# A change to a kernel

A Trainium2 kernel in Tile for eight cores. Each change is traced through the code before it is run; then its result is given, and at the end why.

## The inputs

From the reference program:

~~~python
kernel_name = 'mk_adj_seq_d1_adj_r2_ac45ef'
_drawn_inputs = setup_float32
def setup_float32(seed: int=0):
    np.random.seed(seed)
    _w = jnp.asarray
    def _rec_inputs():
        import jax
        import jax.numpy as jnp
        _gk = jax.random.key(0)
        x = -0.0005207 + 1.001 * jax.random.normal(jax.random.fold_in(_gk, 1), (8, 2048, 128), jnp.float32)
        _w = (1.0 + jnp.arange(2048, dtype=jnp.float32)) ** (-0.5)
        _w = _w / _w.mean()
        _pij = jnp.clip(0.000976562 * _w[:, None] * _w[None, :], 0.0, 1.0)
        _a = jax.random.uniform(jax.random.fold_in(_gk, 2), (8, 2048, 2048)) < _pij
        _a = jnp.logical_or(_a, jnp.eye(2048, dtype=bool))
        _af = _a.astype(jnp.float32)
        _af = _af * jax.random.uniform(jax.random.fold_in(_gk, 3), (8, 2048, 2048), jnp.float32, 0.05, 1)
        adj = _af
        return (x, adj)
    x, adj = _rec_inputs()
    def _L0_gnn_setup():
        import jax, jax.numpy as jnp
        import numpy as np
        ALPHA = 0.2
        key = jax.random.key(0)
        ks = jax.random.split(key, 6)
        B, N, F_IN, F_OUT = (4, 2048, 128, 128)
        return {'input': jax.random.normal(ks[0], (B, N, F_IN), dtype=jnp.float32), 'adj': jax.random.uniform(ks[1], (B, N, N), dtype=jnp.float32), 'W': jax.random.normal(ks[2], (F_IN, F_OUT), dtype=jnp.float32) * (np.sqrt(2.0) / np.sqrt(F_IN)), 'a1': jax.random.normal(ks[3], (F_OUT, 1), dtype=jnp.float32) * 0.1, 'a2': jax.random.normal(ks[4], (F_OUT, 1), dtype=jnp.float32) * 0.1, 'bias': jax.random.normal(ks[5], (N, F_OUT), dtype=jnp.float32) * 0.02}
    _L0_gnn_all = _L0_gnn_setup()
    _L0_gnn_in = {k: v for k, v in _L0_gnn_all.items() if k in ('W', 'a1', 'a2', 'bias')}
    del _L0_gnn_all
    return {'x': x, 'adj': adj, 'L0_gnn_W': _L0_gnn_in['W'], 'L0_gnn_a1': _L0_gnn_in['a1'], 'L0_gnn_a2': _L0_gnn_in['a2'], 'L0_gnn_bias': _L0_gnn_in['bias']}
def setup_float32(seed=0):
    import zlib
    import numpy as np
    out = dict(_drawn_inputs(seed))
    spreads = {}
    factors = {'L0_gnn_a1': 3.197, 'L0_gnn_a2': 2.793, 'L0_gnn_bias': 2.837}
    for name, (base, spread) in spreads.items():
        noise = np.random.default_rng([zlib.crc32(name.encode()), seed]).standard_normal(out[name].shape)
        drawn = base * np.exp(spread * noise) if base else spread * noise
        out[name] = jnp.asarray(drawn.astype(out[name].dtype))
    for name, factor in factors.items():
        out[name] = (out[name] * factor).astype(out[name].dtype)
    return out
def setup_inputs():
    return {k: jnp.asarray(v).astype(jnp.bfloat16) for k, v in setup_float32(0).items()}
~~~

## The kernel

This version passes the check below.

~~~python
from contextlib import ExitStack
from concourse import mybir, bass
from concourse.masks import make_identity
from concourse.replica_groups import get_cc_xor_peer_info
B, N, F = 8, 2048, 128
P = 128
NT = N // P
NC, CW = 4, 512
BF = mybir.dt.bfloat16
FH = mybir.dt.float16
F32 = mybir.dt.float32
ACT = mybir.ActivationFunctionType
ALU = mybir.AluOpType
AX = mybir.AxisListType
ET = mybir.EngineType
SW = 256
SLAB = "RRTTTTTT"
ADD = "DPDMMPMPMMPMPMDP"
XHAT = "ADAADADDDDDDDDDD"
ORDER = ("u0 u1 u3 u4 u7 p0 u2 u5 p1 p2 u6 u9 r0 p3 r1 r2 p4 u8 u13 r3 p5 u10 r4 p6 u15 r5 p7 u11 p8 u12 p9 r6 r7 p10 r8 "
         "p11 p12 r9 u14 p13 c0 r10 r11 p14 r12 r13 p15 r14")
POOL = "a1 a1 m3 m4 a5 m6 a5 m9 a7 m8 a7 a10 a10 m11 a12 a12 m13 a15 a15"
GATE = {4: 1, 5: 5, 6: 8, 7: 11}
UBUFS = 7
def input_shard_spec():
    return {
        "x": (("core_a", "core_b", "hbm"), None, None),
        "adj": (("core_a", "core_b", "hbm"), None, None),
    }
def kernel(tc, ins, outs):
    nc = tc.nc
    x, adj = ins["x"], ins["adj"]
    W, a1, a2, bias = ins["L0_gnn_W"], ins["L0_gnn_a1"], ins["L0_gnn_a2"], ins["L0_gnn_bias"]
    out = outs[0]
    with ExitStack() as stack:
        cpool = stack.enter_context(tc.sbuf_pool(name="const", bufs=1))
        epool = stack.enter_context(tc.sbuf_pool(name="ework", bufs=UBUFS))
        wpool = stack.enter_context(tc.sbuf_pool(name="work", bufs=3))
        spool = stack.enter_context(tc.sbuf_pool(name="small", bufs=4))
        yps = stack.enter_context(tc.psum_pool(name="yps", bufs=1))
        aps = stack.enter_context(tc.psum_pool(name="aps", bufs=2))
        xT = cpool.tile([P, N], BF, name="xT")
        xj = cpool.tile([P, NT, F], BF, name="xj")
        Wsb = cpool.tile([P, F], BF, name="Wsb")
        a12 = cpool.tile([P, 2], BF, name="a12")
        bi = cpool.tile([P, NT, F], BF, name="bi")
        adj_v = adj[0].rearrange("(t p) j -> p t j", p=P)
        slabs = [cpool.tile([P, NT * SW], BF, name=f"adj{k}") for k in range(N // SW)]
        def load_slab(k):
            if SLAB[k] == "R":
                return [nc.sync.dma_start(out=slabs[k][:].rearrange("p (t w) -> p t w", w=SW), in_=adj_v[:, :, SW * k:SW * (k + 1)])]
            return [nc.sync.dma_start_transpose(out=slabs[k][:, N * h:N * h + N], in_=adj[0][:, SW * k + P * h:SW * k + P * h + P])
                    for h in range(2)]
        nc.sync.dma_start(out=Wsb[:], in_=W[:, :])
        nc.sync.dma_start_transpose(out=xT[:], in_=x[0])
        nc.scalar.dma_start(out=a12[:, 0:1], in_=a1[:, :])
        nc.scalar.dma_start(out=a12[:, 1:2], in_=a2[:, :])
        ident = cpool.tile([P, P], BF, name="ident")
        make_identity(nc, ident[:])
        f08 = cpool.tile([P, N], FH, name="f08")
        f02 = cpool.tile([P, N], FH, name="f02")
        f2 = cpool.tile([P, NT], F32, name="f2")
        f2n = cpool.tile([P, NT], F32, name="f2n")
        wz = cpool.tile([P, 512], BF, name="wz")
        Z = cpool.tile([P, NT], F32, name="Z")
        wact = cpool.tile([P, 1], F32, name="wact")
        WT = cpool.tile([P, F], BF, name="WT")
        wsp = cpool.tile([P, 2, 2], BF, name="wsp")
        yT = cpool.tile([P, N], BF, name="yT")
        every = cpool.tile([P, B, NT * F], BF, name="every")
        sync_on = lambda d, m: tc.add_manual_dep(
            d.ins, m.ins.name, mybir.DependencyInfo(mybir.DependencyClass.Sync, mybir.DependencyReason.DATA), reason="pace the loads")
        with tc.manual_schedule(engines={ET.PE, ET.DVE, ET.Activation, ET.Pool, ET.SP}):
            for k in range(N // SW):
                if k not in GATE:
                    load_slab(k)
            nc.vector.memset(wz[:], 0.0)
            nc.scalar.activation(out=wact[:], in_=wz[:, 0:1], func=ACT.Exp)
            warm = aps.tile([P, 512], F32, name="warm", tag="aT")
            def warm_mm(n, w=512):
                for _ in range(n):
                    nc.tensor.matmul(warm[:, 0:w], lhsT=wz[:, 0:P], rhs=wz[:, 0:w], start=True, stop=True)
            warm_mm(4)
            wt_ps = yps.tile([P, F], BF, name="wt_ps", tag="y0")
            nc.tensor.transpose(wt_ps[:], Wsb[:], ident[:])
            warm_mm(1)
            nc.vector.tensor_copy(out=WT[:], in_=wt_ps[:])
            wa_ps = yps.tile([P, 2], F32, name="wa_ps", tag="y1")
            nc.tensor.matmul(wa_ps[:], lhsT=WT[:], rhs=a12[:], start=True, stop=True)
            warm_mm(4)
            nc.vector.tensor_copy(out=wsp[:, :, 0], in_=wa_ps[:])
            nc.vector.tensor_tensor(out=wsp[:, :, 1], in0=wa_ps[:], in1=wsp[:, :, 0], op=ALU.subtract)
            f2_ps = aps.tile([P, NT, 2], F32, name="f2_ps", tag="aT")
            f1_ps = [yps.tile([P, 512], F32, name=f"f1_{c}", tag=f"y{(c + 2) % 4}") for c in range(4)]
            for c in range(4):
                for h in range(2):
                    nc.tensor.matmul(f1_ps[c][:], lhsT=wsp[:, 0, h:h + 1].to_broadcast([P, P]), rhs=xT[:, 512 * c:512 * c + 512],
                                     start=(h == 0), stop=(h == 1))
                if c == 1:
                    for jt in range(NT):
                        nc.tensor.matmul(f2_ps[:, jt, :], lhsT=xT[:, P * jt:P * jt + P], rhs=wsp[:, 1, :], start=True, stop=True)
            def evac(eng, dst, c, scale):
                if eng is nc.vector:
                    eng.tensor_scalar(out=dst[:, 512 * c:512 * c + 512], in0=f1_ps[c][:], scalar1=scale, scalar2=None, op0=ALU.mult)
                else:
                    eng.activation(out=dst[:, 512 * c:512 * c + 512], in_=f1_ps[c][:], func=ACT.Copy, scale=scale)
            evac(nc.vector, f08, 0, 0.8)
            evac(nc.scalar, f08, 1, 0.8)
            nc.vector.tensor_reduce(out=f2[:], in_=f2_ps[:], axis=AX.X, op=ALU.add)
            nc.vector.tensor_scalar(out=f2n[:], in0=f2[:], scalar1=-0.8, scalar2=None, op0=ALU.mult)
            evac(nc.vector, f08, 2, 0.8)
            evac(nc.scalar, f08, 3, 0.8)
            for c in range(4):
                evac(nc.scalar, f02, c, 0.2)
            xj_ps = aps.tile([P, NT, F], BF, name="xj_ps", tag="aT")
            for jt in range(NT):
                nc.tensor.transpose(xj_ps[:, jt, :], xT[:, P * jt:P * jt + P], ident[:])
            nc.scalar.copy(out=xj[:], in_=xj_ps[:])
            us, ss, aTs, Pts, xhs, halves = {}, {}, {}, {}, {}, {}
            def st_u(jt):
                u = us[jt] = epool.tile([P, N], FH, name="u")
                nc.vector.tensor_scalar(out=u[:], in0=f08[:], scalar1=f2n[:, jt:jt + 1], scalar2=f2[:, jt:jt + 1],
                                        op0=ALU.max, op1=ALU.add)
                if ADD[jt] == "D":
                    nc.vector.tensor_tensor(out=u[:], in0=u[:], in1=f02[:], op=ALU.add)
            def st_a(jt):
                h = halves[jt] = halves.get(jt, -1) + 1
                sl = slice(1024 * h, 1024 * h + 1024)
                nc.gpsimd.tensor_tensor(out=us[jt][:, sl], in0=us[jt][:, sl], in1=f02[:, sl], op=ALU.add)
            def st_dma(jt):
                nc.gpsimd.dma_start(out=us[jt][:], in_=f02[:], accum_op=ALU.add)
            def st_t(jt):
                k, o = P * jt // SW, P * jt % SW
                if SLAB[k] == "T":
                    aTs[jt] = slabs[k][:, N * (jt % 2):N * (jt % 2) + N]
                    return
                aT = aps.tile([P, N], BF, name="aT", tag="aT")
                for t in range(NT):
                    nc.tensor.transpose(aT[:, t * P:(t + 1) * P], slabs[k][:, SW * t + o:SW * t + o + P], ident[:])
                aTs[jt] = aT[:]
            def st_m(jt):
                s = ss[jt] = wpool.tile([P, N], FH, name="s")
                m = nc.vector.tensor_tensor(out=s[:], in0=aTs[jt], in1=us[jt][:], op=ALU.mult)
                for k, after in GATE.items():
                    if after == jt:
                        for d in load_slab(k):
                            sync_on(d, m)
                if jt == max(GATE.values()):
                    d = nc.sync.dma_start(out=bi[:].rearrange("p (c k) f -> p c (k f)", c=4),
                                          in_=bias[:, :].rearrange("(c p k) f -> p c (k f)", c=4, k=4))
                    sync_on(d, m)
            def st_e(jt):
                Pt = Pts[jt] = wpool.tile([P, N], BF, name="Pt", bufs=4)
                nc.scalar.activation(out=Pt[:], in_=ss[jt][:], func=ACT.Exp, accum_out=Z[:, jt:jt + 1])
            def st_r(jt):
                rz = spool.tile([P, 1], F32, name="rz")
                nc.vector.reciprocal(out=rz[:], in_=Z[:, jt:jt + 1])
                xh = xhs[jt] = spool.tile([P, F], BF, name="xh")
                if XHAT[jt] == "D":
                    nc.vector.tensor_scalar(out=xh[:], in0=xj[:, jt, :], scalar1=rz[:], scalar2=None, op0=ALU.mult)
                else:
                    nc.scalar.activation(out=xh[:], in_=xj[:, jt, :], func=ACT.Copy, scale=rz[:])
            y = [yps.tile([P, 512], F32, name=f"y{c}", tag=f"y{c}") for c in range(4)]
            def st_y(jt):
                for c in range(4):
                    nc.tensor.matmul(y[c][:], lhsT=xhs[jt][:], rhs=Pts[jt][:, 512 * c:512 * c + 512],
                                     start=(jt == 0), stop=(jt == NT - 1))
            pool_order = POOL.split()
            cc = None
            st_t(0)
            for tok in ORDER.split():
                op, k = tok[0], int(tok[1:])
                if op == "u":
                    st_u(k)
                elif op == "p":
                    if k + 1 < NT:
                        st_t(k + 1)
                    st_m(k)
                    st_e(k)
                elif op == "c":
                    assert not pool_order
                    cc = stack.enter_context(tc.collective(replica_groups=[list(range(8))], shared_outs=[every[:]], sems=2 * NC))
                else:
                    st_r(k)
                    st_y(k)
                while pool_order and int(pool_order[0][1:]) in us:
                    pt = pool_order.pop(0)
                    if pt[0] == "a":
                        st_a(int(pt[1:]))
                    else:
                        st_dma(int(pt[1:]))
            o_ps = [aps.tile([P, 2, 512], F32, name=f"o_ps{h}", tag="aT") for h in range(2)]
            for c in range(4):
                o = o_ps[c // 2][:, c % 2, :]
                nc.tensor.matmul(o, lhsT=ident[:], rhs=bi[:, 4 * c:4 * c + 4, :], start=True, stop=False, skip_group_check=True)
                for k in range(4):
                    nc.tensor.matmul(o[:, k * P:(k + 1) * P], lhsT=xT[:, 512 * c + k:512 * c + 512:4], rhs=ident[:],
                                     start=False, stop=False, skip_group_check=True)
            st_r(NT - 1)
            st_y(NT - 1)
            def copy(c, dst, src):
                if c % 2 == 0:
                    nc.scalar.copy(out=dst, in_=src)
                else:
                    nc.vector.tensor_copy(out=dst, in_=src)
            def rows(c):
                o = o_ps[c // 2][:, c % 2, :]
                for k in range(4):
                    nc.tensor.matmul(o[:, k * P:(k + 1) * P], lhsT=yT[:, 512 * c + k:512 * c + 512:4], rhs=Wsb[:],
                                     start=False, stop=(k == 3), skip_group_check=True)
            for c in range(2):
                copy(c, yT[:, 512 * c:512 * c + 512], y[c][:])
            for c in range(4):
                rows(c)
                if c < 2:
                    copy(c, yT[:, 512 * (c + 2):512 * (c + 2) + 512], y[c + 2][:])
                copy(c, every[:, 0, 512 * c:512 * c + 512], o_ps[c // 2][:, c % 2, :])
        out_v = out.rearrange("b (c p k) f -> p c b (k f)", c=4, k=4)
        for arm in tc.SwitchCoreId([ET.Pool, ET.SP], n=128):
            rank = arm.logical % 8
            info = {r: get_cc_xor_peer_info(arm.logical - rank + r, r) for r in range(1, 8)}
            near = [r for r in range(1, 8) if bin(info[r].peer_dma_mask).count("1") == 16]
            far = [r for r in range(1, 8) if r not in near]
            if rank:
                to = info[rank]
                for c in range(NC):
                    sl = slice(CW * c, CW * c + CW)
                    cc.remote_dma(every[:, rank, sl], every[:, 0, sl], remote_sem=cc.sems[c + (NC if rank in far else 0)],
                                  pid=to.peer_pid, routing_id=to.peer_routing_id, dma_engine_mask=to.peer_dma_mask)
            else:
                assert near == [1, 2, 3]
                cc.wait_entry_barrier(synchronizes=[])
                nc.sync.dma_start(out=out_v[:, :, 0, :], in_=every[:, 0, :].rearrange("p (c w) -> p c w", c=4))
                for g, (lo, hi) in enumerate([(1, 4), (4, 8)]):
                    n = sum(bin(info[r].peer_dma_mask).count("1") for r in range(lo, hi))
                    for c in range(NC):
                        sl = slice(CW * c, CW * c + CW)
                        cc.wait_inc(cc.sems[NC * g + c], n, acquire=[every[:, lo:hi, sl]])
                        nc.sync.dma_start(out=out_v[:, c, lo:hi, :], in_=every[:, lo:hi, sl])
~~~

## The check

Each version is built for the chip and then run in the instruction-level simulator with its race detector on. The run must end, and the outputs must be finite and agree with the reference within bounds. A version can fail by a data race, a semaphore race, a deadlock, NaN or inf, wrong values, a read of memory that it has not written, or a refusal by the build. The simulator fills memory that was never written with NaN and refuses most reads of bytes that still belong to an earlier tile. Tile gives a tile its slot at its first write; tiles of one tag take their slots in the order in which the code first writes them, while other ready work may be reordered; a deadlock over slots is found when the kernel is built. The race detector takes semaphore waits and drains, with what follows from them, as order. Queue order serves between TensorE's matmuls and transposes, except in the row-tile case below; on another engine it does not order a compute instruction's write after an earlier compute instruction's read, whatever the distance. It also counts as data races, when nothing orders them, two engines on one PSUM bank and 32-partition quadrant, reads included; two matmuls from different row tiles of one tiling mode into one bank and quadrant; and two Pool instructions in which different Q7 cores both read or both write the same 16 partitions, the cores being counted from each operand's start partition. A wait on an engine's compute instruction covers its earlier compute instructions. Most reads of SBUF or PSUM bytes last written under another tensor's name are refused, padding included.

## Change 1, to the kernel above

~~~diff
--- before.py
+++ after.py
@@ -13,20 +13,62 @@
 ALU = mybir.AluOpType
 AX = mybir.AxisListType
 ET = mybir.EngineType
-SW = 256
-SLAB = "RRTTTTTT"
-ADD = "DPDMMPMPMMPMPMDP"
-XHAT = "ADAADADDDDDDDDDD"
-ORDER = ("u0 u1 u3 u4 u7 p0 u2 u5 p1 p2 u6 u9 r0 p3 r1 r2 p4 u8 u13 r3 p5 u10 r4 p6 u15 r5 p7 u11 p8 u12 p9 r6 r7 p10 r8 "
-         "p11 p12 r9 u14 p13 c0 r10 r11 p14 r12 r13 p15 r14")
-POOL = "a1 a1 m3 m4 a5 m6 a5 m9 a7 m8 a7 a10 a10 m11 a12 a12 m13 a15 a15"
-GATE = {4: 1, 5: 5, 6: 8, 7: 11}
+KIND = "TRTTRTTTTTTTTTTT"
+ADD = "DPMPPMPMPDPMPPDP"
+XHAT = "ADAAAAADDDADDDDD"
+ORDER = ("u0 u3 t1 u2 u1 p0 p1 u5 u8 t4 r0 u4 u6 p2 p3 p4 u7 r1 u13 r2 r3 p5 u10 r4 p6 u11 p7 r5 p8 u9 u12 r6 p9 r7 r8 "
+         "p10 p11 r9 u15 p12 r10 p13 u14 p14 r11 r12 p15 r13 r14 r15")
+POOL = "a1 a1 a3 m2 a3 a4 a4 m5 a8 a6 a6 m7 a8 a10 m11 a10 a13 a12 a12 a13 a15 a15"
+GATE = [-1, -1, -1, -1, -1, 0, 2, 2, 5, 5, 7, 7, 8, 8, 11]
+BIAS_AFTER = 8
 UBUFS = 7
+Z_LO, Z_HI, F_MAX = 1e-25, 1e25, 30000.0
 def input_shard_spec():
     return {
         "x": (("core_a", "core_b", "hbm"), None, None),
         "adj": (("core_a", "core_b", "hbm"), None, None),
     }
+def safe_y(nc, epool, wpool, spool, yps, ops, adj_sb, KIND, col, block, xT, xj, wsp, f2, ident, take_y):
+    H = N // 2
+    f1 = [epool.tile([P, H], F32, name=f"f1f{h}", tag="u") for h in range(2)]
+    for c in range(4):
+        ps = yps.tile([P, 512], F32, name="f1g", tag=f"y{c}")
+        for h in range(2):
+            nc.tensor.matmul(ps[:], lhsT=wsp[:, 0, h:h + 1].to_broadcast([P, P]), rhs=xT[:, 512 * c:512 * c + 512],
+                             start=(h == 0), stop=(h == 1))
+        nc.vector.tensor_copy(out=f1[c // 2][:, 512 * (c % 2):512 * (c % 2) + 512], in_=ps[:])
+    y = [yps.tile([P, 512], F32, name=f"yf{c}", tag=f"y{c}") for c in range(4)]
+    for jt in range(NT):
+        j = col[jt]
+        m = spool.tile([P, 4], F32, name="m")
+        z = spool.tile([P, 4], F32, name="zf")
+        s, Pt = [], wpool.tile([P, N], BF, name="Pf", tag="Pt", bufs=4)
+        for h in range(2):
+            e = epool.tile([P, H], F32, name="ef", tag="u")
+            nc.vector.tensor_scalar(out=e[:], in0=f1[h][:], scalar1=f2[:, j:j + 1], scalar2=None, op0=ALU.add)
+            nc.vector.scalar_tensor_tensor(out=e[:], in0=e[:], scalar=0.2, in1=e[:], op0=ALU.mult, op1=ALU.max)
+            if KIND[jt] == "T":
+                a = adj_sb[jt][:, H * h:H * h + H]
+            else:
+                ps = ops.tile([P, H], BF, name="aTf", tag="o3")
+                for t in range(8):
+                    nc.tensor.transpose(ps[:, t * P:(t + 1) * P], block(jt, 8 * h + t), ident[:])
+                a = ps[:]
+            nc.vector.tensor_tensor(out=e[:], in0=a, in1=e[:], op=ALU.mult)
+            nc.vector.tensor_reduce(out=m[:, h:h + 1], in_=e[:], axis=AX.X, op=ALU.max)
+            s.append(e)
+        nc.vector.tensor_tensor(out=m[:, 2:3], in0=m[:, 0:1], in1=m[:, 1:2], op=ALU.max)
+        nc.vector.tensor_scalar(out=m[:, 3:4], in0=m[:, 2:3], scalar1=-1.0, scalar2=None, op0=ALU.mult)
+        for h in range(2):
+            nc.scalar.activation(out=Pt[:, H * h:H * h + H], in_=s[h][:], func=ACT.Exp, bias=m[:, 3:4], accum_out=z[:, h:h + 1])
+        nc.vector.tensor_tensor(out=z[:, 2:3], in0=z[:, 0:1], in1=z[:, 1:2], op=ALU.add)
+        nc.vector.reciprocal(out=z[:, 3:4], in_=z[:, 2:3])
+        xh = spool.tile([P, F], BF, name="xf", tag="xh")
+        nc.vector.tensor_scalar(out=xh[:], in0=xj[:, j, :], scalar1=z[:, 3:4], scalar2=None, op0=ALU.mult)
+        for c in range(4):
+            nc.tensor.matmul(y[c][:], lhsT=xh[:], rhs=Pt[:, 512 * c:512 * c + 512], start=(jt == 0), stop=(jt == NT - 1))
+    for c in range(4):
+        take_y(c, y)
 def kernel(tc, ins, outs):
     nc = tc.nc
     x, adj = ins["x"], ins["adj"]
@@ -38,28 +80,43 @@
         wpool = stack.enter_context(tc.sbuf_pool(name="work", bufs=3))
         spool = stack.enter_context(tc.sbuf_pool(name="small", bufs=4))
         yps = stack.enter_context(tc.psum_pool(name="yps", bufs=1))
-        aps = stack.enter_context(tc.psum_pool(name="aps", bufs=2))
+        psum = stack.enter_context(ExitStack())
+        aps = psum.enter_context(tc.psum_pool(name="aps", bufs=2))
         xT = cpool.tile([P, N], BF, name="xT")
         xj = cpool.tile([P, NT, F], BF, name="xj")
         Wsb = cpool.tile([P, F], BF, name="Wsb")
         a12 = cpool.tile([P, 2], BF, name="a12")
         bi = cpool.tile([P, NT, F], BF, name="bi")
         adj_v = adj[0].rearrange("(t p) j -> p t j", p=P)
-        slabs = [cpool.tile([P, NT * SW], BF, name=f"adj{k}") for k in range(N // SW)]
-        def load_slab(k):
-            if SLAB[k] == "R":
-                return [nc.sync.dma_start(out=slabs[k][:].rearrange("p (t w) -> p t w", w=SW), in_=adj_v[:, :, SW * k:SW * (k + 1)])]
-            return [nc.sync.dma_start_transpose(out=slabs[k][:, N * h:N * h + N], in_=adj[0][:, SW * k + P * h:SW * k + P * h + P])
-                    for h in range(2)]
+        loads, col = [], {}
+        for k in range(NT):
+            last = next((l for l in reversed(loads) if l[0] == "R"), None)
+            if KIND[k] == "R" and last is not None and len(last[1]) == 1:
+                last[1].append(k)
+                continue
+            loads.append((KIND[k], [k], sum(1 if l[0] == "T" else 2 for l in loads)))
+        adj_sb = {}
+        for i, (kind, tiles, c0) in enumerate(loads):
+            tl = cpool.tile([P, N * len(tiles)], BF, name=f"adj{i}")
+            for h, k in enumerate(tiles):
+                adj_sb[k], col[k] = tl, c0 + h
+        def load(i):
+            kind, tiles, c0 = loads[i]
+            src = adj[0][:, P * c0:P * (c0 + len(tiles))]
+            dst = adj_sb[tiles[0]]
+            if kind == "T":
+                return nc.sync.dma_start_transpose(out=dst[:], in_=src)
+            return nc.sync.dma_start(out=dst[:].rearrange("p (t w) -> p t w", t=NT), in_=src.rearrange("(t p) j -> p t j", p=P))
         nc.sync.dma_start(out=Wsb[:], in_=W[:, :])
         nc.sync.dma_start_transpose(out=xT[:], in_=x[0])
         nc.scalar.dma_start(out=a12[:, 0:1], in_=a1[:, :])
-        nc.scalar.dma_start(out=a12[:, 1:2], in_=a2[:, :])
+        nc.gpsimd.dma_start(out=a12[:, 1:2], in_=a2[:, :])
         ident = cpool.tile([P, P], BF, name="ident")
         make_identity(nc, ident[:])
         f08 = cpool.tile([P, N], FH, name="f08")
         f02 = cpool.tile([P, N], FH, name="f02")
-        f2 = cpool.tile([P, NT], F32, name="f2")
+        f12 = cpool.tile([P, NT, 2], F32, name="f12")
+        f2 = f12[:, :, 1]
         f2n = cpool.tile([P, NT], F32, name="f2n")
         wz = cpool.tile([P, 512], BF, name="wz")
         Z = cpool.tile([P, NT], F32, name="Z")
@@ -67,13 +124,15 @@
         WT = cpool.tile([P, F], BF, name="WT")
         wsp = cpool.tile([P, 2, 2], BF, name="wsp")
         yT = cpool.tile([P, N], BF, name="yT")
+        ones = cpool.tile([P, 1], BF, name="ones")
+        flg = cpool.tile([1, 1], mybir.dt.int32, name="flg")
         every = cpool.tile([P, B, NT * F], BF, name="every")
         sync_on = lambda d, m: tc.add_manual_dep(
             d.ins, m.ins.name, mybir.DependencyInfo(mybir.DependencyClass.Sync, mybir.DependencyReason.DATA), reason="pace the loads")
         with tc.manual_schedule(engines={ET.PE, ET.DVE, ET.Activation, ET.Pool, ET.SP}):
-            for k in range(N // SW):
-                if k not in GATE:
-                    load_slab(k)
+            for i in range(len(loads)):
+                if GATE[i] < 0:
+                    load(i)
             nc.vector.memset(wz[:], 0.0)
             nc.scalar.activation(out=wact[:], in_=wz[:, 0:1], func=ACT.Exp)
             warm = aps.tile([P, 512], F32, name="warm", tag="aT")
@@ -83,14 +142,14 @@
             warm_mm(4)
             wt_ps = yps.tile([P, F], BF, name="wt_ps", tag="y0")
             nc.tensor.transpose(wt_ps[:], Wsb[:], ident[:])
-            warm_mm(1)
+            warm_mm(2)
             nc.vector.tensor_copy(out=WT[:], in_=wt_ps[:])
             wa_ps = yps.tile([P, 2], F32, name="wa_ps", tag="y1")
             nc.tensor.matmul(wa_ps[:], lhsT=WT[:], rhs=a12[:], start=True, stop=True)
             warm_mm(4)
             nc.vector.tensor_copy(out=wsp[:, :, 0], in_=wa_ps[:])
             nc.vector.tensor_tensor(out=wsp[:, :, 1], in0=wa_ps[:], in1=wsp[:, :, 0], op=ALU.subtract)
-            f2_ps = aps.tile([P, NT, 2], F32, name="f2_ps", tag="aT")
+            f2_ps = aps.tile([P, NT, 2, 2], F32, name="f2_ps", tag="aT")
             f1_ps = [yps.tile([P, 512], F32, name=f"f1_{c}", tag=f"y{(c + 2) % 4}") for c in range(4)]
             for c in range(4):
                 for h in range(2):
@@ -98,7 +157,7 @@
                                      start=(h == 0), stop=(h == 1))
                 if c == 1:
                     for jt in range(NT):
-                        nc.tensor.matmul(f2_ps[:, jt, :], lhsT=xT[:, P * jt:P * jt + P], rhs=wsp[:, 1, :], start=True, stop=True)
+                        nc.tensor.matmul(f2_ps[:, jt], lhsT=xT[:, P * jt:P * jt + P], rhs=wsp[:], start=True, stop=True)
             def evac(eng, dst, c, scale):
                 if eng is nc.vector:
                     eng.tensor_scalar(out=dst[:, 512 * c:512 * c + 512], in0=f1_ps[c][:], scalar1=scale, scalar2=None, op0=ALU.mult)
@@ -106,20 +165,31 @@
                     eng.activation(out=dst[:, 512 * c:512 * c + 512], in_=f1_ps[c][:], func=ACT.Copy, scale=scale)
             evac(nc.vector, f08, 0, 0.8)
             evac(nc.scalar, f08, 1, 0.8)
-            nc.vector.tensor_reduce(out=f2[:], in_=f2_ps[:], axis=AX.X, op=ALU.add)
-            nc.vector.tensor_scalar(out=f2n[:], in0=f2[:], scalar1=-0.8, scalar2=None, op0=ALU.mult)
+            nc.vector.tensor_reduce(out=f12[:], in_=f2_ps[:], axis=AX.X, op=ALU.add)
+            nc.vector.tensor_scalar(out=f2n[:], in0=f2, scalar1=-0.8, scalar2=None, op0=ALU.mult)
             evac(nc.vector, f08, 2, 0.8)
             evac(nc.scalar, f08, 3, 0.8)
             for c in range(4):
                 evac(nc.scalar, f02, c, 0.2)
-            xj_ps = aps.tile([P, NT, F], BF, name="xj_ps", tag="aT")
-            for jt in range(NT):
-                nc.tensor.transpose(xj_ps[:, jt, :], xT[:, P * jt:P * jt + P], ident[:])
-            nc.scalar.copy(out=xj[:], in_=xj_ps[:])
+            bad = cpool.tile([P, 3 * NT], BF, name="bad")
+            lim = cpool.tile([P, 3 * NT], F32, name="lim")
+            def flag(lo, hi, sl, src):
+                nc.gpsimd.tensor_scalar(out=lim[:, sl], in0=src, scalar1=hi, scalar2=lo, op0=ALU.min, op1=ALU.max)
+                nc.gpsimd.tensor_tensor(out=bad[:, sl], in0=lim[:, sl], in1=src, op=ALU.not_equal)
+            nc.gpsimd.memset(ones[:], 1.0)
+            flag(-F_MAX, F_MAX, slice(NT, 3 * NT), f12[:].rearrange("p t a -> p (t a)"))
+            xj_ps = [yps.tile([P, 8, F], BF, name=f"xj_ps{h}", tag=f"y{h + 2}") for h in range(2)]
+            def st_x():
+                for h in range(2):
+                    for jt in range(8):
+                        o = P * (8 * h + jt)
+                        nc.tensor.transpose(xj_ps[h][:, jt, :], xT[:, o:o + P], ident[:])
+                    nc.scalar.copy(out=xj[:, 8 * h:8 * h + 8, :], in_=xj_ps[h][:])
             us, ss, aTs, Pts, xhs, halves = {}, {}, {}, {}, {}, {}
             def st_u(jt):
-                u = us[jt] = epool.tile([P, N], FH, name="u")
-                nc.vector.tensor_scalar(out=u[:], in0=f08[:], scalar1=f2n[:, jt:jt + 1], scalar2=f2[:, jt:jt + 1],
+                c = col[jt]
+                u = us[jt] = epool.tile([P, N], FH, name="u", tag="u")
+                nc.vector.tensor_scalar(out=u[:], in0=f08[:], scalar1=f2n[:, c:c + 1], scalar2=f2[:, c:c + 1],
                                         op0=ALU.max, op1=ALU.add)
                 if ADD[jt] == "D":
                     nc.vector.tensor_tensor(out=u[:], in0=u[:], in1=f02[:], op=ALU.add)
@@ -129,111 +199,129 @@
                 nc.gpsimd.tensor_tensor(out=us[jt][:, sl], in0=us[jt][:, sl], in1=f02[:, sl], op=ALU.add)
             def st_dma(jt):
                 nc.gpsimd.dma_start(out=us[jt][:], in_=f02[:], accum_op=ALU.add)
+            def block(jt, t):
+                _, tiles, c0 = next(l for l in loads if jt in l[1])
+                o = P * (len(tiles) * t + col[jt] - c0)
+                return adj_sb[jt][:, o:o + P]
             def st_t(jt):
-                k, o = P * jt // SW, P * jt % SW
-                if SLAB[k] == "T":
-                    aTs[jt] = slabs[k][:, N * (jt % 2):N * (jt % 2) + N]
-                    return
-                aT = aps.tile([P, N], BF, name="aT", tag="aT")
-                for t in range(NT):
-                    nc.tensor.transpose(aT[:, t * P:(t + 1) * P], slabs[k][:, SW * t + o:SW * t + o + P], ident[:])
-                aTs[jt] = aT[:]
+                if KIND[jt] == "T":
+                    aTs[jt] = adj_sb[jt][:]
+                elif jt not in aTs:
+                    aT = aps.tile([P, N], BF, name="aT", tag="aT")
+                    for t in range(NT):
+                        nc.tensor.transpose(aT[:, t * P:(t + 1) * P], block(jt, t), ident[:])
+                    aTs[jt] = aT[:]
             def st_m(jt):
                 s = ss[jt] = wpool.tile([P, N], FH, name="s")
                 m = nc.vector.tensor_tensor(out=s[:], in0=aTs[jt], in1=us[jt][:], op=ALU.mult)
-                for k, after in GATE.items():
+                for i, after in enumerate(GATE):
                     if after == jt:
-                        for d in load_slab(k):
-                            sync_on(d, m)
-                if jt == max(GATE.values()):
+                        sync_on(load(i), m)
+                if jt == BIAS_AFTER:
                     d = nc.sync.dma_start(out=bi[:].rearrange("p (c k) f -> p c (k f)", c=4),
                                           in_=bias[:, :].rearrange("(c p k) f -> p c (k f)", c=4, k=4))
                     sync_on(d, m)
             def st_e(jt):
-                Pt = Pts[jt] = wpool.tile([P, N], BF, name="Pt", bufs=4)
+                Pt = Pts[jt] = wpool.tile([P, N], BF, name="Pt", tag="Pt", bufs=4)
                 nc.scalar.activation(out=Pt[:], in_=ss[jt][:], func=ACT.Exp, accum_out=Z[:, jt:jt + 1])
             def st_r(jt):
                 rz = spool.tile([P, 1], F32, name="rz")
                 nc.vector.reciprocal(out=rz[:], in_=Z[:, jt:jt + 1])
-                xh = xhs[jt] = spool.tile([P, F], BF, name="xh")
+                xh = xhs[jt] = spool.tile([P, F], BF, name="xh", tag="xh")
                 if XHAT[jt] == "D":
-                    nc.vector.tensor_scalar(out=xh[:], in0=xj[:, jt, :], scalar1=rz[:], scalar2=None, op0=ALU.mult)
+                    nc.vector.tensor_scalar(out=xh[:], in0=xj[:, col[jt], :], scalar1=rz[:], scalar2=None, op0=ALU.mult)
                 else:
-                    nc.scalar.activation(out=xh[:], in_=xj[:, jt, :], func=ACT.Copy, scale=rz[:])
-            y = [yps.tile([P, 512], F32, name=f"y{c}", tag=f"y{c}") for c in range(4)]
+                    nc.scalar.activation(out=xh[:], in_=xj[:, col[jt], :], func=ACT.Copy, scale=rz[:])
+            y = []
             def st_y(jt):
                 for c in range(4):
                     nc.tensor.matmul(y[c][:], lhsT=xhs[jt][:], rhs=Pts[jt][:, 512 * c:512 * c + 512],
                                      start=(jt == 0), stop=(jt == NT - 1))
             pool_order = POOL.split()
             cc = None
-            st_t(0)
             for tok in ORDER.split():
                 op, k = tok[0], int(tok[1:])
+                if op == "r" and k == NT - 1:
+                    break
                 if op == "u":
                     st_u(k)
+                elif op == "t":
+                    st_t(k)
                 elif op == "p":
-                    if k + 1 < NT:
-                        st_t(k + 1)
+                    st_t(k)
                     st_m(k)
                     st_e(k)
-                elif op == "c":
-                    assert not pool_order
-                    cc = stack.enter_context(tc.collective(replica_groups=[list(range(8))], shared_outs=[every[:]], sems=2 * NC))
+                    if k == 0:
+                        st_x()
+                        y += [yps.tile([P, 512], F32, name=f"y{c}", tag=f"y{c}") for c in range(4)]
                 else:
                     st_r(k)
                     st_y(k)
                 while pool_order and int(pool_order[0][1:]) in us:
                     pt = pool_order.pop(0)
-                    if pt[0] == "a":
-                        st_a(int(pt[1:]))
+                    (st_a if pt[0] == "a" else st_dma)(int(pt[1:]))
+                if cc is None and not pool_order and tok == "p15":
+                    cc = stack.enter_context(tc.collective(replica_groups=[list(range(8))], shared_outs=[every[:]], sems=6))
+            psum.close()
+            with tc.psum_pool(name="ops", bufs=1) as ops:
+                o_ps = {}
+                def start_rows(c):
+                    o = o_ps[c] = ops.tile([P, 512], F32, name=f"o{c}", tag=f"o{c}")
+                    nc.tensor.matmul(o[:], lhsT=ident[:], rhs=bi[:, 4 * c:4 * c + 4, :], start=True, stop=False, skip_group_check=True)
+                    for k in range(4):
+                        nc.tensor.matmul(o[:, k * P:(k + 1) * P], lhsT=xT[:, 512 * c + k:512 * c + 512:4], rhs=ident[:],
+                                         start=False, stop=False, skip_group_check=True)
+                def rows(c):
+                    for k in range(4):
+                        nc.tensor.matmul(o_ps[c][:, k * P:(k + 1) * P], lhsT=yT[:, 512 * c + k:512 * c + 512:4], rhs=Wsb[:],
+                                         start=False, stop=(k == 3), skip_group_check=True)
+                def copy(c, dst, src):
+                    if c % 2 == 0:
+                        nc.scalar.copy(out=dst, in_=src)
                     else:
-                        st_dma(int(pt[1:]))
-            o_ps = [aps.tile([P, 2, 512], F32, name=f"o_ps{h}", tag="aT") for h in range(2)]
-            for c in range(4):
-                o = o_ps[c // 2][:, c % 2, :]
-                nc.tensor.matmul(o, lhsT=ident[:], rhs=bi[:, 4 * c:4 * c + 4, :], start=True, stop=False, skip_group_check=True)
-                for k in range(4):
-                    nc.tensor.matmul(o[:, k * P:(k + 1) * P], lhsT=xT[:, 512 * c + k:512 * c + 512:4], rhs=ident[:],
-                                     start=False, stop=False, skip_group_check=True)
-            st_r(NT - 1)
-            st_y(NT - 1)
-            def copy(c, dst, src):
-                if c % 2 == 0:
-                    nc.scalar.copy(out=dst, in_=src)
-                else:
-                    nc.vector.tensor_copy(out=dst, in_=src)
-            def rows(c):
-                o = o_ps[c // 2][:, c % 2, :]
-                for k in range(4):
-                    nc.tensor.matmul(o[:, k * P:(k + 1) * P], lhsT=yT[:, 512 * c + k:512 * c + 512:4], rhs=Wsb[:],
-                                     start=False, stop=(k == 3), skip_group_check=True)
-            for c in range(2):
-                copy(c, yT[:, 512 * c:512 * c + 512], y[c][:])
-            for c in range(4):
-                rows(c)
-                if c < 2:
-                    copy(c, yT[:, 512 * (c + 2):512 * (c + 2) + 512], y[c + 2][:])
-                copy(c, every[:, 0, 512 * c:512 * c + 512], o_ps[c // 2][:, c % 2, :])
+                        nc.vector.tensor_copy(out=dst, in_=src)
+                def take_y(c, y):
+                    copy(c, yT[:, 512 * c:512 * c + 512], y[c][:])
+                for c in range(3):
+                    start_rows(c)
+                st_r(NT - 1)
+                flag(Z_LO, Z_HI, slice(0, NT), Z[:])
+                st_y(NT - 1)
+                fl = ops.tile([1, 3 * NT], F32, name="fl", tag="o3")
+                nc.tensor.matmul(fl[:], lhsT=ones[:], rhs=bad[:], start=True, stop=True)
+                take_y(0, y)
+                take_y(1, y)
+                nc.vector.tensor_reduce(out=flg[:], in_=fl[:], axis=AX.X, op=ALU.add)
+                take_y(2, y)
+                take_y(3, y)
+                unsafe = nc.values_load(flg[0:1, 0:1], engines=[ET.PE, ET.DVE, ET.Activation], min_val=0, max_val=P * 3 * NT)
+                with tc.If(unsafe > 0):
+                    safe_y(nc, epool, wpool, spool, yps, ops, adj_sb, KIND, col, block, xT, xj, wsp, f2, ident, take_y)
+                start_rows(3)
+                for c in range(4):
+                    rows(c)
+                    copy(c, every[:, 0, 512 * c:512 * c + 512], o_ps[c][:])
         out_v = out.rearrange("b (c p k) f -> p c b (k f)", c=4, k=4)
+        pieces = [((1,), 0, 4), ((4, 5), 0, 4), ((2, 3), 0, 2), ((6, 7), 0, 2), ((2, 3), 2, 4), ((6, 7), 2, 4)]
         for arm in tc.SwitchCoreId([ET.Pool, ET.SP], n=128):
             rank = arm.logical % 8
             info = {r: get_cc_xor_peer_info(arm.logical - rank + r, r) for r in range(1, 8)}
-            near = [r for r in range(1, 8) if bin(info[r].peer_dma_mask).count("1") == 16]
-            far = [r for r in range(1, 8) if r not in near]
             if rank:
                 to = info[rank]
                 for c in range(NC):
                     sl = slice(CW * c, CW * c + CW)
-                    cc.remote_dma(every[:, rank, sl], every[:, 0, sl], remote_sem=cc.sems[c + (NC if rank in far else 0)],
+                    sem = next(cc.sems[i] for i, (who, lo, hi) in enumerate(pieces) if rank in who and lo <= c < hi)
+                    cc.remote_dma(every[:, rank, sl], every[:, 0, sl], remote_sem=sem,
                                   pid=to.peer_pid, routing_id=to.peer_routing_id, dma_engine_mask=to.peer_dma_mask)
             else:
-                assert near == [1, 2, 3]
                 cc.wait_entry_barrier(synchronizes=[])
-                nc.sync.dma_start(out=out_v[:, :, 0, :], in_=every[:, 0, :].rearrange("p (c w) -> p c w", c=4))
-                for g, (lo, hi) in enumerate([(1, 4), (4, 8)]):
-                    n = sum(bin(info[r].peer_dma_mask).count("1") for r in range(lo, hi))
-                    for c in range(NC):
-                        sl = slice(CW * c, CW * c + CW)
-                        cc.wait_inc(cc.sems[NC * g + c], n, acquire=[every[:, lo:hi, sl]])
-                        nc.sync.dma_start(out=out_v[:, c, lo:hi, :], in_=every[:, lo:hi, sl])
+                def write(who, lo, hi):
+                    for b in who:
+                        nc.sync.dma_start(out=out_v[:, lo:hi, b, :],
+                                          in_=every[:, b, CW * lo:CW * hi].rearrange("p (c w) -> p c w", c=hi - lo))
+                write((0,), 0, 2)
+                write((0,), 2, 4)
+                for i, (who, lo, hi) in enumerate(pieces):
+                    n = (hi - lo) * sum(bin(info[r].peer_dma_mask).count("1") for r in who)
+                    cc.wait_inc(cc.sems[i], n, acquire=[every[:, who[0]:who[-1] + 1, CW * lo:CW * hi]])
+                    write(who, lo, hi)
~~~

### Trace

1. The diff, in order.
- Constants: `SLAB`/`SW` become a per-tile `KIND`; `ORDER`, `POOL`, `ADD`, `XHAT` and `GATE` are new, plus `BIAS_AFTER` and limits.
- `safe_y`: a fallback on tags `u`, `Pt`, `xh`, `m`, `zf`, `y0`-`y3` and `o3`.
- `aps` moves to its own `ExitStack`; loads become 15 tiles, with `col` and `load(i)`; a2 loads from the Pool queue.
- `f2` becomes a view of `f12`; `f2_ps` becomes [P,16,2,2].
- `flag`, `bad`, `lim`, `ones`, `flg` are new; `xj_ps` is split over tags y2 and y3.
- `psum.close()`, pool `ops` with tags o0-o3, `values_load`, and `tc.If`.
- Collective entry moves to p15; 6 semaphores instead of 8; `pieces` and `write` are new.

2. Loads. `KIND` has R at tiles 1 and 4, and tile 4 joins tile 1's load, so 15 loads result, matching 15 `GATE` entries. c0 runs 0, 1 (two columns), 3, 4, 5, ... 15. So col is 0:0, 1:1, 4:2, 2:3, 3:4, 5:5 and so on: every column exactly once. The paired tile is 4096 elements, viewed as 16 by 256. `block` gives `P * (2 * t + col - c0)`, which lies inside row t. `f2`, `f2n` and `xj` use `col`; `Z` uses jt in both writer and reader. The sum over j is only permuted, so the result is unaffected.

3. Gates. Load 5 (tile 6) follows m0; loads 6,7 (tiles 7,8) follow m2; 8,9 (9,10) m5; 10,11 (11,12) m7; 12,13 (13,14) m8; 14 (tile 15) m11. Each p comes later than its gate. bi is loaded after m8 and first read by `start_rows`, emitted after the loop. No cycle.

4. Does slot reuse in `u` (7 buffers) lock? The u order is 0,3,2,1,5,8,4,6,7,13,10,11,9,12,15,14. Live count peaks at 6, after u6 (3,2,5,8,4,6). The eighth (u6) takes u0's slot, with p0 already emitted; u9 comes after p8, and u14 after p7. Every release precedes its reuse.

5. Pool order. `ADD` has P at 1,3,4,6,8,10,12,13,15; `POOL` carries two `a` for each, and `m` for 2,5,7,11, matching M. At u1: a1 a1 a3 m2 a3. At u4: a4 a4 m5 a8. At u6: a6 a6. At u7: m7 a8. At u10 a10; at u11 m11 a10 a13; at u12 a12 a12 a13; at u15 a15 a15. Each is emitted before its p, so the mult depends on the finished u. The list is empty before p15, so `cc` is set.

6. Pt has 4 buffers. p4 leaves 1,2,3,4 live after r0; p14 leaves 11,12,13,14; p15 follows r11 and r12. Each fifth tile finds its predecessor's `st_y` already emitted. The s tiles (3) are consumed by the Exp right after, and each xh by the next matmuls.

7. PSUM tags. `aT`: warm, f2_ps, aT for 1, aT for 4; two buffers of two banks. The aT for 1 takes warm's, the aT for 4 f2_ps's, which the reduce has read. yps: y2 holds f1_0, then xj_ps0, then y[2]; y3 likewise. xj_ps is first written in `st_x` at p0, and the y tiles are created afterwards and first written at r0. xj is written by the scalar copies before r0 reads it. Four banks plus four banks make eight.

8. f2_ps. The rhs `wsp[:]` is [P, a, s] with s the high and residual parts; reducing X leaves [P,NT,2], and index 1 is a2's. Its columns are 64 fp32, within one bank; each matmul is start and stop alone. `f2[:, c:c+1]` is a [P,1] scalar pointer with a row stride, legal.

9. Flags. `flag` clamps then compares, all SBUF on Pool, partition 0 start throughout, so the same cores serve the same partitions. bad columns 16..47 are written early, 0..15 after Z is complete (all 16 Exp emitted by p15). ones is memset. The matmul with lhsT [P,1] and rhs [P,48] writes fl [1,48], fully, with start=True. Nothing unwritten is read. Z is a sum of 2048 modest exponentials and f1, f2 are small, so the count is 0 and the branch is not taken.

10. Is the reduce into `flg`, int32, refused as low-precision accumulation? The operand is fp32 PSUM, the output 4 bytes wide in SBUF, and the DVE computes fp32 internally and exactly below 2^24, as the Trainium skill's VectorE page says; the total is at most 6144. Whether the builder's check admits int32 is not printed. It stays as a residual risk, not a finding.

11. `psum.close()` frees aps' four banks while yps stays below it; ops takes four tags of one bank: o0-o2 and o3 shared by fl, aTf and finally o3. All aT tiles are last read by p4's mult, long before. o3 after fl: the reduce reads fl before the If. `start_rows(3)` comes after the If, with a fresh start=True over the bank. The other open groups sit in their own banks, so fl's and aTf's bit clearing cannot reach o0-o2.

12. `safe_y`, built even if skipped. `f1f` 2 slots of 4096 bytes, `ef` 2 per trip: 4 of 7 live, then s is free after Exp. The y tags are released by the `take_y` calls outside. The mult has one PSUM input. Only PE, DVE and ACT work there, the same three engines that `values_load` names. yT is written outside and rewritten inside, with rows after. How the builder joins branch semaphores under `manual_schedule` is not shown; Tile's If is a discrete scheduling unit.

13. SBUF: slabs 64 KiB, every 32, u 28, Pt 16, s 12, six 4 KiB tiles 24, small ones a few: about 180 KiB, far from the limit.

14. Collective. Entry at p15 precedes the Z flag on Pool; the flag waits only for local Exp and for no peer, so no cross-core cycle forms. Rank 1 signals sem 0 four times; 4,5 sem 1 four times each; 2,3 sems 2 and 4 twice each; 6,7 sems 3 and 5 twice each. Wait n is `(hi - lo) * sum(popcount)`, the total of all increments on that semaphore, so no partial set can meet it. Does acquire cover what `write` reads? The ranks in each piece are adjacent, and columns `CW*lo:CW*hi` equal those sent. Pieces cover all 7 ranks by 4 chunks once.

15. Output shape: `out_v[:, lo:hi, b, :]` is [P, hi-lo, 512], and the source reshapes to the same. Rank 0's own part is written in two halves after every[:,0] is produced.

16. No race, cycle or wrong index is found. The riskiest new access is the reuse of bank o3 by fl, aTf and o3 around `tc.If`, closed by the reduce into `flg` before the branch and by `start=True` in `start_rows(3)`. Remaining doubt lies in builder checks on the int32 reduce and the conditional. The forecast is a pass.

Verdict before the run: it passes the check (chance of passing: 71 in 100).

### Result

The version was refused by the build.

~~~text
AssertionError: tensor_tensor on nc.gpsimd: not_equal with in0 dt.float32, in1 dt.float32 and out dt.bfloat16 has no Pool-engine datapath: with a floating-point out the Pool engine runs only pow, or add, subtract and mult on floating-point inputs (neuron-cc: NCC_IBIR766 "the Pool engine only supports pow/add/subtract/mult for float TensorTensor", or NCC_IXCG966 / NCC_IXCG083 when in0 is a 32- or 64-bit integer); use nc.vector.tensor_tensor
~~~

## Trying a fix

The build refuses a `not_equal` tensor_tensor on `nc.gpsimd` with `in0` and `in1` float32 and `out` bfloat16: with a floating-point output the Pool engine runs only pow, add, subtract and mult. The change's helper `flag` issues exactly that: `lim` and `src` are F32 and `bad` is BF. Its first call, on `f12`, already reaches it; the second, on `Z`, uses the same line. The preceding clamp is a tensor_scalar and is not the instruction named. A repair must keep a 0-or-1 flag in `bad`, since `ones` sums its columns and `unsafe > 0` tests the total. Subtracting on Pool would give signed differences that can cancel, so the comparison goes to VectorE, as the message advises. The other Pool tensor_tensor, in `st_a`, is an add and stays.

~~~diff
--- before.py
+++ after.py
@@ -176,5 +176,5 @@
             def flag(lo, hi, sl, src):
                 nc.gpsimd.tensor_scalar(out=lim[:, sl], in0=src, scalar1=hi, scalar2=lo, op0=ALU.min, op1=ALU.max)
-                nc.gpsimd.tensor_tensor(out=bad[:, sl], in0=lim[:, sl], in1=src, op=ALU.not_equal)
+                nc.vector.tensor_tensor(out=bad[:, sl], in0=lim[:, sl], in1=src, op=ALU.not_equal)
             nc.gpsimd.memset(ones[:], 1.0)
             flag(-F_MAX, F_MAX, slice(NT, 3 * NT), f12[:].rearrange("p t a -> p (t a)"))
~~~

Both comparisons now run on VectorE, with inputs and output in SBUF from partition 0, so the named refusal goes. VectorE now waits for Pool's clamp twice: after the reduce into `f12`, and after the last Exp. Neither clamp depends on a later VectorE instruction, so no cycle forms, and no space is added. What weighs against a pass is what the early refusal hid: the int32 reduce into `flg`, `values_load`, and the pools reused inside `tc.If`. Chance of passing: 66 in 100.

The patched version was refused by the build.

~~~text
ValueError: Not accumulating in float32! This might be a precision bug. Fix or silence `with nc.allow_low_precision(reason=...):`
~~~

### A second try, on top of the first

The first try's fault is gone: the `not_equal` refusal no longer shows, and another that it hid does. The message quotes no line, but says that an accumulation is not in float32. `flg` is the [1, 1] int32 tile, and `nc.vector.tensor_reduce(out=flg[:], in_=fl[:], axis=AX.X, op=ALU.add)` adds the 48 float32 columns of `fl` straight into it. Every other reduce (`f12`, `m`) and every `accum_out` (`Z`, `z`) writes F32, so this is the only fit among the printed lines. The sum must be formed in float32 and still arrive as int32 for `values_load`. A float32 tile takes the reduce and a copy converts it; the total is a whole number of at most 6144, so the conversion is exact. Silencing the check would leave the fault.

~~~diff
--- before.py
+++ after.py
@@ -127,4 +127,5 @@
         ones = cpool.tile([P, 1], BF, name="ones")
         flg = cpool.tile([1, 1], mybir.dt.int32, name="flg")
+        flgf = cpool.tile([1, 1], F32, name="flgf")
         every = cpool.tile([P, B, NT * F], BF, name="every")
         sync_on = lambda d, m: tc.add_manual_dep(
@@ -292,5 +293,6 @@
                 take_y(0, y)
                 take_y(1, y)
-                nc.vector.tensor_reduce(out=flg[:], in_=fl[:], axis=AX.X, op=ALU.add)
+                nc.vector.tensor_reduce(out=flgf[:], in_=fl[:], axis=AX.X, op=ALU.add)
+                nc.vector.tensor_copy(out=flg[:], in_=flgf[:])
                 take_y(2, y)
                 take_y(3, y)
~~~

The reduce now writes `flgf` in float32, and only the copy touches int32, so the accumulation check has nothing left to refuse. The copy follows the reduce on VectorE with the dependence tracked by Tile, and the load of `flg` waits for the copy. The new tile costs 4 bytes of data in a partition, against ample room. Still unproved are `values_load`, the conditional under `manual_schedule`, the tags reused inside it and the regrouped collective semaphores, any of which may hold a third fault. Chance of passing: 69 in 100.

The patched version passed the check.

The run confirms that both refusals are gone; the patched version was not run on a chip. Both patches cure their faults for the check: the comparison still sets 0 or 1, and the sum is formed in float32. The first gives up keeping the comparisons on Pool beside VectorE's work; the second adds one copy. The second try's sentence that silencing the check would leave the fault goes too far: VectorE computes in fp32, exactly at a total of at most 6144, and the message itself offers `nc.allow_low_precision`. That patch meets a rule of the build and is not expected to change a value. The clamp could have moved to VectorE too. If the count is 0, as step 9 expects, `safe_y` stayed unexecuted and is not proven.

## Why change 1 failed

Two rules of the build decide the case. Pool's two-tensor instruction accepts few operations when its output is floating-point, and a comparison is not among them; that rule comes from the first message. Before the change, the printed Pool two-tensor calls were float adds, which it allows.

The second rule comes from the second message, as the passing patch bears it out: an add-reduce on VectorE whose output is not float32 is refused unless it is explicitly permitted. It does not reach every accumulation, since the `accum_op=ALU.add` DMA of `st_dma` writes the float16 `u` and is accepted. Before the change, the kernel's one printed reduce wrote `f2`, and its `accum_out` wrote `Z`, both `F32`.

On a chip. The build refuses this version, so no program exists and nothing reaches a chip.

The trace in hindsight. Step 9 went wrong. It reads "`flag` clamps then compares, all SBUF on Pool, partition 0 start throughout, so the same cores serve the same partitions". It tested memory, partitions and cores, and took the operation itself for granted, though engine, operation and dtypes all stood in the printed diff.

Step 10 asked the right question about the int32 reduce and left it as a residual risk. The second run's message quotes no line, but the pass after a patch to this reduce alone shows that the build did refuse it. The step's argument that the DVE computes in fp32 and that the total is at most 6144 bears on the value, not on the build's test of the output dtype. In the patched version the reduce writes `flgf` and a copy fills `flg`.

A recount of steps 2, 3 and 5 to 8, of the live count in step 4 and of the counts in step 14 agrees with the code. The pass forecast in step 16 fell with step 9, and would have fallen with step 10 as well.

To carry over. When a change puts a new ALU operation on `nc.gpsimd`, check the operation together with its input and output dtypes against what Pool runs: here a two-tensor `not_equal` with a floating-point output was refused, while the float `add` of the same kernel was accepted. Check likewise that every VectorE add-reduce writes float32, with any conversion to an integer afterwards, or that the low precision is permitted explicitly; a small total does not lift the refusal.
